# A change to a kernel

A Trainium2 kernel in Tile for eight cores. Each change is traced through the code before it is run; then its result is given, and at the end why.

## The inputs

From the reference program:

~~~python
kernel_name = 'mk_conv_seq_d1_conv_nhwc256_f00ea6'
~~~

The reference program's inputs, by name, type and shape, before any split over the cores:

~~~text
x: bfloat16 [16, 64, 64, 256]
L0_conv_qkv_w: bfloat16 [256, 768]
L0_conv_qkv_b: bfloat16 [768]
L0_conv_proj_w: bfloat16 [256, 256]
L0_conv_proj_b: bfloat16 [256]
L0_conv_n1_w: bfloat16 [256]
L0_conv_n1_b: bfloat16 [256]
L0_conv_n2_w: bfloat16 [256]
L0_conv_n2_b: bfloat16 [256]
L0_conv_mlp_w1: bfloat16 [256, 512]
L0_conv_mlp_b1: bfloat16 [512]
L0_conv_mlp_w2: bfloat16 [512, 256]
L0_conv_mlp_b2: bfloat16 [256]
~~~

## The kernel

This version passes the check below.

~~~python
import numpy as np
import concourse.bass as bass
import concourse.tile as tile
from concourse import mybir
from concourse.libnrt import ArmIdentity
from concourse.kernels.custom_comms.operand import get_peer_info
BF = mybir.dt.bfloat16
F32 = mybir.dt.float32
U16 = mybir.dt.uint16
ACT = mybir.ActivationFunctionType
ALU = mybir.AluOpType
POOL = mybir.EngineType.Pool
SP = mybir.EngineType.SP
NARM = 512
Q0 = [0, 9, 18, 27, 36, 45, 54]
QN = [9, 9, 9, 9, 9, 9, 10]
K0 = [0, 8, 17, 26, 35, 44, 53]
STYPE = [0, 1, 1, 1, 1, 1, 2]
SCALE = 32 ** -0.5
BIG = -30000.0
def input_shard_spec():
    return {"x": (("core_a", "core_b", "hbm"), None, None, None)}
def _rel(s, i):
    return min(max(i - 1, 0), 61) - K0[s]
def _mask_tables():
    left = np.zeros((128, 128), np.float32)
    for r in range(9):
        for a in range(11):
            for b in range(11):
                if not (r <= a <= r + 2):
                    left[r, a * 11 + b] = BIG
                if not (r <= b <= r + 2):
                    left[9 + r, a * 11 + b] = BIG
    offs = {}
    cols = []
    o = 0
    for ty, s in ((0, 0), (1, 1), (2, 6)):
        for blk in range(7):
            offs[(ty, blk)] = o
            for i in range(Q0[s], Q0[s] + QN[s]):
                for j in range(Q0[blk], Q0[blk] + QN[blk]):
                    v = np.zeros(32, np.float32)
                    v[_rel(s, i)] = 1.0
                    v[9 + _rel(blk, j)] = 1.0
                    cols.append(v)
                    o += 1
    right = np.stack(cols, axis=1)
    l4 = np.zeros((128, 128), np.float32)
    r4 = np.zeros((128, o), np.float32)
    for g in range(4):
        l4[32 * g:32 * g + 32] = left[:32]
        r4[32 * g:32 * g + 32] = right
    return l4, r4, offs, o
def kernel(tc, ins, outs):
    nc = tc.nc
    I = {k.replace("L0_conv_", ""): v for k, v in ins.items()}
    x2d = I["x"].rearrange("b h w c -> (b h w) c")
    out2d = outs[0].rearrange("b h w c -> (b h w) c")
    l4, r4, moffs, mtot = _mask_tables()
    l4_d = nc.inline_tensor(l4, name="mask_left")
    r4_d = nc.inline_tensor(r4, name="mask_right")
    eye_d = nc.inline_tensor(np.eye(128, dtype=np.float32), name="eye128")
    log2pa = {}
    for k in range(NARM):
        a = ArmIdentity(k, n=NARM)
        log2pa[(a.node_id_4, a.logical)] = a.pa
    from contextlib import ExitStack
    es = ExitStack()
    with es:
        sb = lambda name, bufs: es.enter_context(tc.sbuf_pool(name=name, bufs=bufs))
        es.enter_context(tc.manual_schedule(engines={mybir.EngineType.Activation, mybir.EngineType.PE}))
        cp = sb("const", 1)
        xp = sb("xp", 16)
        hp = sb("hp", 2)
        h2p = sb("h2p", 4)
        qkp = sb("qkp", 2)
        wp_ = sb("wp_", 2)
        vp = sb("vp", 2)
        pp = sb("pp", 2)
        rp = sb("rp", 2)
        tp = sb("tp", 2)
        up = sb("up", 3)
        gp = sb("gp", 4)
        op = sb("op", 2)
        sp = sb("sp", 2)
        psS = es.enter_context(tc.psum_pool(name="psS", bufs=1))
        psO = es.enter_context(tc.psum_pool(name="psO", bufs=1))
        psW = es.enter_context(tc.psum_pool(name="psW", bufs=3))
        xT = [[xp.tile([128, 2, 512], BF, name=f"xT{i}_{j}", tag="xT") for j in range(8)] for i in range(2)]
        def load(img):
            for j in range(8):
                nc.sync.dma_start_transpose(xT[img][j][:], x2d[img * 4096 + j * 512: img * 4096 + (j + 1) * 512, :])
        def const(shape, dt, name):
            return cp.tile(shape, dt, name=name)
        wqkv_raw = gp.tile([128, 2, 768], BF, name="wqkv_raw", tag="G")
        w1_raw = gp.tile([128, 2, 512], BF, name="w1_raw", tag="G")
        wqkv = const([128, 2, 768], BF, "wqkv")
        wp = const([128, 2, 256], BF, "wp")
        w1 = const([128, 2, 512], BF, "w1")
        w2 = const([128, 4, 256], BF, "w2")
        vecs = const([128, 18], BF, "vecs")
        vecf = const([128, 18], F32, "vecf")
        b1c = const([128, 4], BF, "b1c")
        b2b = const([128, 2, 256], BF, "b2b")
        ident = const([128, 128], BF, "ident")
        ml = const([128, 128], BF, "ml")
        mr = const([128, mtot], BF, "mr")
        ones = const([128, 32], BF, "ones")
        qkb = const([128, 2], F32, "qkb")
        pbe = const([128, 2], F32, "pbe")
        b1e = const([128, 4], F32, "b1e")
        vbb = const([128, 2], BF, "vbb")
        SET = "natural_log_exp_and_others"
        def load(img, js):
            for j in js:
                nc.sync.dma_start_transpose(xT[img][j][:], x2d[img * 4096 + j * 512: img * 4096 + (j + 1) * 512, :])
        load(0, range(2))
        nc.scalar.preload_act_table_set(SET)
        with nc.allow_non_contiguous_dma("small vectors"):
            vec = lambda nm, c, n, q: q.dma_start(vecs[:, c:c + n], I[nm].rearrange("(m p) -> p m", p=128))
            nc.scalar.dma_start(wqkv_raw[:], I["qkv_w"].rearrange("(k p) m -> p k m", p=128))
            vec("n1_w", 0, 2, nc.scalar)
            vec("n1_b", 2, 2, nc.scalar)
            vec("qkv_b", 8, 6, nc.scalar)
            load(0, range(2, 4))
            nc.gpsimd.dma_start(ml[:], l4_d[:])
            nc.gpsimd.dma_start(mr[:], r4_d[:])
            load(0, range(4, 8))
            vec("n2_w", 4, 2, nc.gpsimd)
            vec("n2_b", 6, 2, nc.gpsimd)
            vec("proj_b", 14, 2, nc.gpsimd)
            nc.gpsimd.dma_start(ident[:], eye_d[:])
            nc.sync.dma_start(wp[:], I["proj_w"].rearrange("(k p) m -> p k m", p=128))
            nc.sync.dma_start(w1_raw[:], I["mlp_w1"].rearrange("(k p) m -> p k m", p=128))
            nc.sync.dma_start(w2[:], I["mlp_w2"].rearrange("(k p) m -> p k m", p=128))
            nc.sync.dma_start(b1c[:], I["mlp_b1"].rearrange("(m p) -> p m", p=128))
            for t in range(2):
                nc.sync.dma_start(b2b[:, t, :], I["mlp_b2"][:].partition_broadcast(128))
        load(1, range(8))
        nc.vector.memset(ones[:], 1.0)
        def fold0():
            nc.vector.tensor_copy(vecf[:, 0:4], vecs[:, 0:4])
            nc.vector.tensor_copy(vecf[:, 8:14], vecs[:, 8:14])
            for k in range(2):
                nc.vector.tensor_scalar(wqkv[:, k, :], wqkv_raw[:, k, :], vecf[:, k:k + 1], None, op0=ALU.mult)
        def fold_bias(dst, w, m, src, add):
            pb = psW.tile([128, 512], F32, name="pw", tag="w")
            for k in range(2):
                nc.tensor.matmul(pb[:, 0:1], w[:, k, m * 128:(m + 1) * 128], src[k], start=(k == 0), stop=(k == 1))
            nc.vector.tensor_tensor(dst, pb[:, 0:1], add, op=ALU.add)
        def fold1():
            n1b = [vecs[:, 2 + k:3 + k] for k in range(2)]
            for m in range(2):
                fold_bias(qkb[:, m:m + 1], wqkv_raw, m, n1b, vecf[:, 8 + m:9 + m])
            for m in range(2):
                fold_bias(vbb[:, m:m + 1], wqkv_raw, 4 + m, n1b, vecf[:, 12 + m:13 + m])
        def fold2():
            nc.vector.tensor_copy(vecf[:, 4:8], vecs[:, 4:8])
            nc.vector.tensor_copy(vecf[:, 14:16], vecs[:, 14:16])
            for k in range(2):
                nc.vector.tensor_scalar(w1[:, k, :], w1_raw[:, k, :], vecf[:, 4 + k:5 + k], None, op0=ALU.mult)
            for m in range(2):
                fold_bias(pbe[:, m:m + 1], wp, m, [vbb[:, k:k + 1] for k in range(2)], vecf[:, 14 + m:15 + m])
            for m in range(4):
                fold_bias(b1e[:, m:m + 1], w1_raw, m, [vecs[:, 6 + k:7 + k] for k in range(2)], b1c[:, m:m + 1])
        class Asinh:
            def __init__(self, dst, src, before=None, eng=None):
                self.dst, self.src, self.before = dst, src, before
                self.eng = eng or nc.gpsimd
            def prep(self):
                if self.before:
                    self.before()
                self.u = up.tile([128, 2, 512], F32, name="u", tag="u")
                self.eng.tensor_tensor(self.u[:], self.src[:], self.src[:], op=ALU.mult)
            def ln(self):
                nc.scalar.activation(self.u[:], self.u[:], ACT.Ln, bias=1.0)
            def p1(self):
                self.ln()
                self.root()
            def root(self):
                u, x = self.u, self.src
                nc.scalar.activation(u[:], u[:], ACT.Exp, scale=0.5)
                sg = tp.tile([128, 2, 512], BF, name="sg", tag="sg")
                nc.vector.tensor_scalar(sg[:].bitcast(U16), x[:].bitcast(U16), 0x7FFF, None, op0=ALU.bitwise_and)
                nc.vector.tensor_tensor(u[:], sg[:], u[:], op=ALU.add)
            def p2(self):
                u, x = self.u, self.src
                sg = tp.tile([128, 2, 512], BF, name="sn", tag="sn", bufs=3)
                d = self.dst
                L = tp.tile([128, 2, 512], BF, name="L", tag="L")
                nc.scalar.activation(L[:], u[:], ACT.Ln)
                nc.vector.tensor_scalar(sg[:].bitcast(U16), x[:].bitcast(U16), 0x8000, 0x3F80, op0=ALU.bitwise_and, op1=ALU.bitwise_or)
                v = lambda t: t[:].rearrange("p k (r c) -> p k r c", c=64)
                self.eng.tensor_tensor(d, v(L), v(sg), op=ALU.mult)
        big = lambda nm: hp.tile([128, 64, 2, 64], BF, name=nm, tag="h")
        h1 = [big("h1")] * 2
        A = [big("A")] * 2
        H2 = {}
        G = {}
        def a1(img, j, eng=None):
            return Asinh(h1[img][:, 8 * j:8 * j + 8].rearrange("p r k c -> p k r c"), xT[img][j], eng=eng)
        def proj(img, j):
            for m in range(2):
                ps = psW.tile([128, 512], F32, name="pw", tag="w")
                for hh in range(2):
                    nc.tensor.matmul(ps[:].rearrange("p (r c) -> p r c", c=64), wp[:, hh, m * 128:(m + 1) * 128],
                                     A[img][:, 8 * j:8 * j + 8, hh, :], start=(hh == 0), stop=(hh == 1))
                xt = xT[img][j]
                nc.vector.scalar_tensor_tensor(xt[:, m, :], ps[:], pbe[:, m:m + 1], xt[:, m, :], op0=ALU.add, op1=ALU.add)
        def a2(img, j, eng=None):
            H2[img, j] = h = h2p.tile([128, 2, 512], BF, name=f"h2_{img}_{j}", tag="h2")
            return Asinh(h[:].rearrange("p k (r c) -> p k r c", c=64), xT[img][j], before=lambda: proj(img, j), eng=eng)
        def qkv(img, s):
            hv = h1[img]
            Kt = qkp.tile([128, 2, 7, 121], BF, name="Kt", tag="K")
            Qt = qkp.tile([128, 2, 640], BF, name="Qt", tag="Q")
            Vt = vp.tile([128, 7, 256], BF, name="Vt", tag="V")
            Wt = wp_.tile([128, 2, 7, 121], BF, name="Wt", tag="W")
            work = []
            def window(b):
                nc.gpsimd.tensor_copy(Wt[:, :, b, :].rearrange("p k (r c) -> p k r c", c=11),
                                      hv[:, K0[s]:K0[s] + 11, :, K0[b]:K0[b] + 11].rearrange("p r k c -> p k r c"))
            def kproj(hh, b0, nb):
                ps = psW.tile([128, 512], F32, name="pw", tag="w")
                for k in range(2):
                    nc.tensor.matmul(ps[:, :nb * 121], wqkv[:, k, (2 + hh) * 128:(3 + hh) * 128],
                                     Wt[:, k, b0:b0 + nb, :].rearrange("p b t -> p (b t)"), start=(k == 0), stop=(k == 1))
                nc.vector.tensor_copy(Kt[:, hh, b0:b0 + nb, :].rearrange("p b t -> p (b t)"), ps[:, :nb * 121])
            def qproj(hh, r0, nr):
                ps = psW.tile([128, 512], F32, name="pw", tag="w")
                for k in range(2):
                    nc.tensor.matmul(ps[:, :nr * 64].rearrange("p (r c) -> p r c", c=64), wqkv[:, k, hh * 128:(hh + 1) * 128],
                                     hv[:, Q0[s] + r0:Q0[s] + r0 + nr, k, :], start=(k == 0), stop=(k == 1))
                nc.vector.tensor_scalar(Qt[:, hh, r0 * 64:(r0 + nr) * 64], ps[:, :nr * 64], qkb[:, hh:hh + 1], None, op0=ALU.add)
            def vproj(b0, nb):
                ps = psW.tile([128, 512], F32, name="pw", tag="w")
                for b in range(nb):
                    for k in range(2):
                        nc.tensor.matmul(ps[:121, b * 256:(b + 1) * 256], Wt[:, k, b0 + b, :], wqkv[:, k, 512:768], start=(k == 0), stop=(k == 1))
                nc.vector.tensor_copy(Vt[:121, b0:b0 + nb, :], ps[:121, :nb * 256].rearrange("p (b c) -> p b c", b=nb))
            def w4():
                for b in range(7):
                    window(b)
            n2 = QN[s] - 5
            work = [w4,
                    lambda: (qproj(0, 0, 5), qproj(0, 5, n2)),
                    lambda: (qproj(1, 0, 5), qproj(1, 5, n2)),
                    lambda: (kproj(0, 0, 4), kproj(0, 4, 3)),
                    lambda: (vproj(0, 2), vproj(2, 2)),
                    lambda: (vproj(4, 2), vproj(6, 1)),
                    lambda: (kproj(1, 0, 4), kproj(1, 4, 3))]
            return (Qt, Kt, Vt), work
        class HG:
            def __init__(self, img, s, blocks, hhs, QKV):
                self.img, self.s, self.blocks, self.hhs = img, s, blocks, hhs
                self.Qt, self.Kt, self.Vt = QKV
                self.nr = QN[s]
                self.offs, o = {}, 0
                for b in blocks:
                    self.offs[b] = o
                    o += self.nr * QN[b]
                self.n = o
                self.m = o * len(hhs)
            def at(self, t, hh, g, lo, n):
                o = self.hhs.index(hh) * self.n + lo
                return t[:121, g, o:o + n]
            def scores(self):
                n, nr, offs = self.n, self.nr, self.offs
                mo = moffs[(STYPE[self.s], self.blocks[0])]
                Qv = self.Qt[:].rearrange("p h (r c) -> p h r c", c=64)
                self.S = S = psS.tile([128, 4, 512], F32, name="S", tag="S")
                for hh in self.hhs:
                    for g in range(4):
                        nc.tensor.matmul(self.at(S, hh, g, 0, n), ml[32 * g:32 * g + 18, :121], mr[32 * g:32 * g + 18, mo:mo + n],
                                         start=True, stop=False, tile_position=(32 * g, 0))
                    for b in self.blocks:
                        w = QN[b]
                        for g in range(4):
                            nc.tensor.matmul(self.at(S, hh, g, offs[b], nr * w),
                                             self.Kt[32 * g:32 * g + 32, hh, b, :],
                                             Qv[32 * g:32 * g + 32, hh, 0:nr, Q0[b]:Q0[b] + w],
                                             start=False, stop=(b == self.blocks[-1]), tile_position=(32 * g, 0))
            def exp(self):
                self.P = P = pp.tile([128, 4, 243], BF, name="P", tag="P")
                nc.scalar.activation(P[:121, :, :self.m], self.S[:121, :, :self.m], ACT.Exp, scale=SCALE)
            def pv(self):
                n, nr, offs, P = self.n, self.nr, self.offs, self.P
                self.O = O = psO.tile([128, 512], F32, name="O", tag="O")
                for e, hh in enumerate(self.hhs):
                    for g in range(4):
                        nc.tensor.matmul(O[32 * g:32 * g + 32, 256 + e * n:256 + e * n + n], ones[:121, :32], self.at(P, hh, g, 0, n),
                                         start=True, stop=True, tile_position=(0, 32 * g))
                for e, hh in enumerate(self.hhs):
                    for b in self.blocks:
                        w = QN[b]
                        for g in range(4):
                            nc.tensor.matmul(O[32 * g:32 * g + 32, e * n + offs[b]:e * n + offs[b] + nr * w],
                                             self.Vt[:121, b, hh * 128 + 32 * g:hh * 128 + 32 * g + 32],
                                             self.at(P, hh, g, offs[b], nr * w),
                                             start=True, stop=True, tile_position=(0, 32 * g))
            def norm_ln(self):
                n = self.n * len(self.hhs)
                self.r = rp.tile([128, 256], F32, name="r", tag="r")
                nc.scalar.activation(self.r[:, :n], self.O[:, 256:256 + n], ACT.Ln)
            def norm(self):
                self.norm_ln()
                self.norm_out()
            def norm_out(self):
                n, nr, s, O, r = self.n * len(self.hhs), self.nr, self.s, self.O, self.r
                nc.scalar.activation(r[:, :n], r[:, :n], ACT.Exp, scale=-1.0)
                rows = A[self.img][:, Q0[s]:Q0[s] + nr]
                b0, w = self.blocks[0], QN[self.blocks[0]]
                if len(self.hhs) == 2:
                    dst = rows[:, :, :, Q0[b0]:Q0[b0] + w].rearrange("p r h c -> p h r c")
                    src = lambda t: t[:, :n].rearrange("p (h r c) -> p h r c", h=2, c=w)
                else:
                    nb = len(self.blocks)
                    dst = rows[:, :, self.hhs[0], Q0[b0]:Q0[b0] + nb * w].rearrange("p r (b c) -> p b r c", c=w)
                    src = lambda t: t[:, :n].rearrange("p (b r c) -> p b r c", b=nb, c=w)
                nc.vector.tensor_tensor(dst, src(O), src(r), op=ALU.mult)
        def head_groups(img, s, QKV):
            step = 3 if QN[s] == 9 else 2
            out = [HG(img, s, list(range(b, b + step)), [hh], QKV) for hh in range(2) for b in range(0, 6, step)]
            return out + [HG(img, s, [6], [0, 1], QKV)]
        def mlp1(img, j):
            g = gp.tile([128, 4, 512], BF, name="G", tag="G")
            h2 = H2[img, j]
            for m in range(4):
                if m == 3:
                    ps = psO.tile([128, 512], F32, name="O", tag="O")
                else:
                    ps = psW.tile([128, 512], F32, name="pw", tag="w")
                for k in range(2):
                    nc.tensor.matmul(ps[:], w1[:, k, m * 128:(m + 1) * 128], h2[:, k, :], start=(k == 0), stop=(k == 1))
                nc.scalar.activation(g[:, m, :], ps[:], ACT.Gelu, bias=b1e[:, m:m + 1])
            G[img, j] = g
        def gelu_batch(img, js):
            nc.scalar.preload_act_table_set("gelu_and_others")
            for j in js:
                mlp1(img, j)
            nc.scalar.preload_act_table_set(SET)
        left = [16]
        opened = []
        OT = {}
        def open_send():
            st = sp.tile([128, 7, 1024], BF, name="st", tag="st")
            cm = tc.collective(replica_groups=[list(range(8))], shared_outs=[st[:]], sems=1, alternate_barrier_sems=True)
            opened.append((cm, cm.__enter__(), st))
        def mlp2(img, j, i):
            if i == 0:
                open_send()
                OT[img, j] = op.tile([128, 1024], BF, name="ot", tag="ot")
            ot = OT[img, j]
            g, xt = G[img, j], xT[img][j]
            ps = psW.tile([128, 512], F32, name="pw", tag="w")
            for t in range(2):
                tt = 2 * i + t
                for k in range(4):
                    nc.tensor.matmul(ps[:, t * 256:(t + 1) * 256], g[:, k, tt::4], w2[:, k, :], start=(k == 0), stop=False)
                for c in range(2):
                    nc.tensor.matmul(ps[:, t * 256 + c * 128:t * 256 + (c + 1) * 128],
                                     xt[:, c, tt::4], ident[:], start=False, stop=(c == 1))
            nc.vector.tensor_tensor(ot[:, i * 512:(i + 1) * 512], ps[:], b2b[:].rearrange("p t c -> p (t c)"), op=ALU.add)
            if i == 1:
                send(img, j * 512, ot)
        def send(img, tok, ot):
            dst = lambda q: out2d[(q * 2 + img) * 4096 + tok:(q * 2 + img) * 4096 + tok + 512, :].rearrange("(p t) c -> p (t c)", t=4)
            cm, cc, st = opened.pop()
            sem = cc.sems[0]
            for arm in tc.SwitchCoreId([POOL, SP], n=NARM):
                r = arm.logical % 8
                base = arm.logical - r
                root = log2pa[(arm.node_id_4, base)]
                if r != 0:
                    pi = get_peer_info(arm.pa, root)
                    cc.remote_dma(st[:, r - 1, :], ot[:], remote_sem=sem, pid=pi.peer_pid,
                                  routing_id=pi.peer_routing_id, dma_engine_mask=pi.peer_dma_mask)
                else:
                    tot = sum(bin(get_peer_info(log2pa[(arm.node_id_4, base + q)], arm.pa).peer_dma_mask).count("1") for q in range(1, 8))
                    cc.wait_entry_barrier(synchronizes=[st[:]])
                    cc.wait_inc(sem, tot, acquire=[st[:]])
                    nc.sync.dma_start(dst(0), ot[:])
                    for q in range(1, 8):
                        nc.sync.dma_start(dst(q), st[:, q - 1, :])
            cm.__exit__(None, None, None)
        au = [a1(0, j, nc.vector) for j in range(4)]
        au[0].prep()
        au[0].p1()
        au[1].prep()
        au[1].p1()
        au[0].p2()
        au[1].p2()
        fold0()
        fold1()
        nxt, work = qkv(0, 0)
        for w in work[:4]:
            w()
        au[2].prep()
        au[2].p1()
        au[3].prep()
        au[3].p1()
        cur = head_groups(0, 0, nxt)
        cur[0].scores()
        for w in work[4:]:
            w()
        au[2].p2()
        plan_a2 = {1 + j: [(0, j)] for j in range(6)}
        plan_a2[7] = [(0, 6), (0, 7)]
        for j in range(6):
            plan_a2[8 + j] = [(1, j)]
        gelu_after = {4: (0, range(0, 4)), 7: (0, range(4, 8)), 10: (1, range(0, 3)), 12: (1, range(3, 5))}
        pcs = []
        prev = None
        pend = au[3]
        ahead = a1(0, 4)
        ahead.prep()
        for g in range(14):
            img, s = divmod(g, 7)
            if g == 1:
                fold2()
            after, wq = [], []
            if g + 1 < 14:
                nxt, work = qkv(*divmod(g + 1, 7))
                work[0]()
                wq = work[1:]
                after = head_groups(*divmod(g + 1, 7), nxt)
            N = len(cur)
            pos = [0, 1, 2, 3, 4] if N == 5 else [0, 1, 3, 4, 6]
            fills = [[] for _ in range(N)]
            mine = [a2(i, j) for i, j in plan_a2.get(g, [])]
            u1, ahead = ahead, None
            if u1:
                fills[pos[0]] += [u1.ln, u1.root]
            if pend:
                fills[pos[1]].append(pend.p2)
            pend = None
            if len(mine) == 2:
                fills[pos[2]] += [mine[0].ln, mine[0].root]
                fills[pos[3]] += [u1.p2, mine[1].ln, mine[1].root]
                fills[pos[4]].append(mine[0].p2)
                pend = mine[1]
            else:
                if u1:
                    fills[pos[2]].append(u1.p2)
                if mine:
                    fills[pos[3]] += [mine[0].ln, mine[0].root]
                    pend = mine[0]
            wslots = [[] for _ in range(N)]
            for i, w in enumerate(wq):
                wslots[i * (N - 1) // len(wq)].append(w)
            quota = -(-len(pcs) // (min([b for b in gelu_after if b >= g], default=13) - g + 1))
            for i in range(N):
                hg = cur[i]
                hg.exp()
                if i + 1 < N:
                    cur[i + 1].scores()
                elif after:
                    after[0].scores()
                if prev:
                    prev.norm_ln()
                if i == pos[2] and len(mine) == 2:
                    mine[1].prep()
                if prev and fills[i]:
                    fills[i].pop(0)()
                if prev:
                    prev.norm_out()
                for f in fills[i]:
                    f()
                for w in wslots[i][:1]:
                    w()
                hg.pv()
                prev = hg
                for w in wslots[i][1:]:
                    w()
                if i == pos[0] and mine:
                    mine[0].prep()
                if pcs and quota > 0 and (i > 0 or quota >= N):
                    mlp2(*pcs.pop(0))
                    quota -= 1
                if i == N - 1 and g < 11:
                    ahead = a1((g + 5) // 8, (g + 5) % 8)
                    ahead.prep()
            cur = after
            if g in gelu_after or g == 13:
                prev.norm()
                prev = None
            if g in gelu_after:
                if pend:
                    pend.p2()
                pend = None
                im, js = gelu_after[g]
                gelu_batch(im, js)
                pcs += [(im, j, i) for j in js for i in range(2)]
        tail = [a2(1, 6, nc.vector), a2(1, 7, nc.vector)]
        tail[0].prep()
        pend.p2()
        tail[0].ln()
        tail[1].prep()
        tail[0].root()
        tail[1].ln()
        while pcs:
            mlp2(*pcs.pop(0))
        tail[1].root()
        tail[0].p2()
        tail[1].p2()
        nc.scalar.preload_act_table_set("gelu_and_others")
        mlp1(1, 5)
        mlp1(1, 6)
        mlp2(1, 5, 0)
        mlp2(1, 5, 1)
        mlp1(1, 7)
        for j in (6, 7):
            for i in range(2):
                mlp2(1, j, i)
~~~

## The check

Each version is built for the chip and then run in the instruction-level simulator with its race detector on. The run must end, and the outputs must be finite and agree with the reference within bounds. A version can fail by a data race, a semaphore race, a deadlock, NaN or inf, wrong values, a read of memory that it has not written, or a refusal by the build. The simulator fills memory that was never written with NaN and refuses most reads of bytes that still belong to an earlier tile. Tile gives a tile its slot at its first write; tiles of one tag take their slots in the order in which the code first writes them, while other ready work may be reordered; a deadlock over slots is found when the kernel is built.

## Change 1, to the kernel above

~~~diff
--- before.py
+++ after.py
@@ -71,16 +71,17 @@
         es.enter_context(tc.manual_schedule(engines={mybir.EngineType.Activation, mybir.EngineType.PE}))
         cp = sb("const", 1)
         xp = sb("xp", 16)
-        hp = sb("hp", 2)
+        hp = sb("hp", 1)
+        h1p = sb("h1p", 3)
         h2p = sb("h2p", 4)
         qkp = sb("qkp", 2)
-        wp_ = sb("wp_", 2)
         vp = sb("vp", 2)
+        dp = es.enter_context(tc.tile_pool(name="dp", bufs=1, space=bass.MemoryType.DRAM))
         pp = sb("pp", 2)
         rp = sb("rp", 2)
         tp = sb("tp", 2)
         up = sb("up", 3)
-        gp = sb("gp", 4)
+        gp = sb("gp", 3)
         op = sb("op", 2)
         sp = sb("sp", 2)
         psS = es.enter_context(tc.psum_pool(name="psS", bufs=1))
@@ -186,19 +187,26 @@
             def p2(self):
                 u, x = self.u, self.src
                 sg = tp.tile([128, 2, 512], BF, name="sn", tag="sn", bufs=3)
-                d = self.dst
+                d = self.dst()
                 L = tp.tile([128, 2, 512], BF, name="L", tag="L")
                 nc.scalar.activation(L[:], u[:], ACT.Ln)
                 nc.vector.tensor_scalar(sg[:].bitcast(U16), x[:].bitcast(U16), 0x8000, 0x3F80, op0=ALU.bitwise_and, op1=ALU.bitwise_or)
                 v = lambda t: t[:].rearrange("p k (r c) -> p k r c", c=64)
                 self.eng.tensor_tensor(d, v(L), v(sg), op=ALU.mult)
-        big = lambda nm: hp.tile([128, 64, 2, 64], BF, name=nm, tag="h")
-        h1 = [big("h1")] * 2
+        big = lambda nm: hp.tile([128, 64, 2, 64], BF, name=nm)
+        Qi, Ki = big("Qi"), big("Ki")
+        H1 = {}
+        Vd = [dp.tile([4096, 256], BF, name=f"Vd{i}") for i in range(2)]
         A = [big("A")] * 2
         H2 = {}
         G = {}
+        def chunk_out(store, img, j, pool, nm):
+            def make():
+                store[img, j] = h = pool.tile([128, 2, 512], BF, name=nm, tag=nm)
+                return h[:].rearrange("p k (r c) -> p k r c", c=64)
+            return make
         def a1(img, j, eng=None):
-            return Asinh(h1[img][:, 8 * j:8 * j + 8].rearrange("p r k c -> p k r c"), xT[img][j], eng=eng)
+            return Asinh(chunk_out(H1, img, j, h1p, "h1"), xT[img][j], eng=eng)
         def proj(img, j):
             for m in range(2):
                 ps = psW.tile([128, 512], F32, name="pw", tag="w")
@@ -208,52 +216,45 @@
                 xt = xT[img][j]
                 nc.vector.scalar_tensor_tensor(xt[:, m, :], ps[:], pbe[:, m:m + 1], xt[:, m, :], op0=ALU.add, op1=ALU.add)
         def a2(img, j, eng=None):
-            H2[img, j] = h = h2p.tile([128, 2, 512], BF, name=f"h2_{img}_{j}", tag="h2")
-            return Asinh(h[:].rearrange("p k (r c) -> p k r c", c=64), xT[img][j], before=lambda: proj(img, j), eng=eng)
-        def qkv(img, s):
-            hv = h1[img]
-            Kt = qkp.tile([128, 2, 7, 121], BF, name="Kt", tag="K")
-            Qt = qkp.tile([128, 2, 640], BF, name="Qt", tag="Q")
-            Vt = vp.tile([128, 7, 256], BF, name="Vt", tag="V")
-            Wt = wp_.tile([128, 2, 7, 121], BF, name="Wt", tag="W")
-            work = []
-            def window(b):
-                nc.gpsimd.tensor_copy(Wt[:, :, b, :].rearrange("p k (r c) -> p k r c", c=11),
-                                      hv[:, K0[s]:K0[s] + 11, :, K0[b]:K0[b] + 11].rearrange("p r k c -> p k r c"))
-            def kproj(hh, b0, nb):
+            return Asinh(chunk_out(H2, img, j, h2p, "h2"), xT[img][j], before=lambda: proj(img, j), eng=eng)
+        def qkv(img, j):
+            h = H1[img, j]
+            Vst = vp.tile([128, 4, 256], BF, name="Vst", tag="Vst")
+            def vproj(i):
+                ps = psW.tile([128, 512], F32, name="pw", tag="w")
+                for t in range(2):
+                    for k in range(2):
+                        nc.tensor.matmul(ps[:, t * 256:(t + 1) * 256], h[:, k, (2 * i + t) * 128:(2 * i + t + 1) * 128],
+                                         wqkv[:, k, 512:768], start=(k == 0), stop=(k == 1))
+                nc.vector.tensor_copy(Vst[:, 2 * i:2 * i + 2, :], ps[:].rearrange("p (t c) -> p t c", t=2))
+                if i == 1:
+                    nc.sync.dma_start(Vd[img][j * 512:(j + 1) * 512, :].rearrange("(t p) c -> p t c", p=128), Vst[:])
+            def proj_to(dst, m, bias):
                 ps = psW.tile([128, 512], F32, name="pw", tag="w")
                 for k in range(2):
-                    nc.tensor.matmul(ps[:, :nb * 121], wqkv[:, k, (2 + hh) * 128:(3 + hh) * 128],
-                                     Wt[:, k, b0:b0 + nb, :].rearrange("p b t -> p (b t)"), start=(k == 0), stop=(k == 1))
-                nc.vector.tensor_copy(Kt[:, hh, b0:b0 + nb, :].rearrange("p b t -> p (b t)"), ps[:, :nb * 121])
-            def qproj(hh, r0, nr):
-                ps = psW.tile([128, 512], F32, name="pw", tag="w")
-                for k in range(2):
-                    nc.tensor.matmul(ps[:, :nr * 64].rearrange("p (r c) -> p r c", c=64), wqkv[:, k, hh * 128:(hh + 1) * 128],
-                                     hv[:, Q0[s] + r0:Q0[s] + r0 + nr, k, :], start=(k == 0), stop=(k == 1))
-                nc.vector.tensor_scalar(Qt[:, hh, r0 * 64:(r0 + nr) * 64], ps[:, :nr * 64], qkb[:, hh:hh + 1], None, op0=ALU.add)
-            def vproj(b0, nb):
-                ps = psW.tile([128, 512], F32, name="pw", tag="w")
-                for b in range(nb):
-                    for k in range(2):
-                        nc.tensor.matmul(ps[:121, b * 256:(b + 1) * 256], Wt[:, k, b0 + b, :], wqkv[:, k, 512:768], start=(k == 0), stop=(k == 1))
-                nc.vector.tensor_copy(Vt[:121, b0:b0 + nb, :], ps[:121, :nb * 256].rearrange("p (b c) -> p b c", b=nb))
-            def w4():
-                for b in range(7):
-                    window(b)
-            n2 = QN[s] - 5
-            work = [w4,
-                    lambda: (qproj(0, 0, 5), qproj(0, 5, n2)),
-                    lambda: (qproj(1, 0, 5), qproj(1, 5, n2)),
-                    lambda: (kproj(0, 0, 4), kproj(0, 4, 3)),
-                    lambda: (vproj(0, 2), vproj(2, 2)),
-                    lambda: (vproj(4, 2), vproj(6, 1)),
-                    lambda: (kproj(1, 0, 4), kproj(1, 4, 3))]
-            return (Qt, Kt, Vt), work
+                    nc.tensor.matmul(ps[:], wqkv[:, k, m * 128:(m + 1) * 128], h[:, k, :], start=(k == 0), stop=(k == 1))
+                d = dst[:, 8 * j:8 * j + 8, m % 2, :]
+                p = ps[:].rearrange("p (r c) -> p r c", c=64)
+                if bias:
+                    nc.vector.tensor_scalar(d, p, qkb[:, m:m + 1], None, op0=ALU.add)
+                else:
+                    nc.vector.tensor_copy(d, p)
+            return [lambda: vproj(0), lambda: vproj(1), lambda: proj_to(Ki, 2, False), lambda: proj_to(Ki, 3, False),
+                    lambda: proj_to(Qi, 0, True), lambda: proj_to(Qi, 1, True)]
+        def windows(img, s):
+            Kt = qkp.tile([128, 2, 7, 121], BF, name="Kt", tag="K")
+            Vt = vp.tile([128, 7, 256], BF, name="Vt", tag="V")
+            vd = Vd[img][:].rearrange("(r c) d -> r c d", c=64)
+            for b in range(7):
+                nc.sync.dma_start(Vt[:121, b, :], vd[K0[s]:K0[s] + 11, K0[b]:K0[b] + 11, :])
+            for b in range(7):
+                nc.gpsimd.tensor_copy(Kt[:, :, b, :].rearrange("p k (r c) -> p k r c", c=11),
+                                      Ki[:, K0[s]:K0[s] + 11, :, K0[b]:K0[b] + 11].rearrange("p r k c -> p k r c"))
+            return head_groups(img, s, (Kt, Vt))
         class HG:
             def __init__(self, img, s, blocks, hhs, QKV):
                 self.img, self.s, self.blocks, self.hhs = img, s, blocks, hhs
-                self.Qt, self.Kt, self.Vt = QKV
+                self.Kt, self.Vt = QKV
                 self.nr = QN[s]
                 self.offs, o = {}, 0
                 for b in blocks:
@@ -267,7 +268,6 @@
             def scores(self):
                 n, nr, offs = self.n, self.nr, self.offs
                 mo = moffs[(STYPE[self.s], self.blocks[0])]
-                Qv = self.Qt[:].rearrange("p h (r c) -> p h r c", c=64)
                 self.S = S = psS.tile([128, 4, 512], F32, name="S", tag="S")
                 for hh in self.hhs:
                     for g in range(4):
@@ -278,7 +278,7 @@
                         for g in range(4):
                             nc.tensor.matmul(self.at(S, hh, g, offs[b], nr * w),
                                              self.Kt[32 * g:32 * g + 32, hh, b, :],
-                                             Qv[32 * g:32 * g + 32, hh, 0:nr, Q0[b]:Q0[b] + w],
+                                             Qi[32 * g:32 * g + 32, Q0[self.s]:Q0[self.s] + nr, hh, Q0[b]:Q0[b] + w],
                                              start=False, stop=(b == self.blocks[-1]), tile_position=(32 * g, 0))
             def exp(self):
                 self.P = P = pp.tile([128, 4, 243], BF, name="P", tag="P")
@@ -334,9 +334,9 @@
                     nc.tensor.matmul(ps[:], w1[:, k, m * 128:(m + 1) * 128], h2[:, k, :], start=(k == 0), stop=(k == 1))
                 nc.scalar.activation(g[:, m, :], ps[:], ACT.Gelu, bias=b1e[:, m:m + 1])
             G[img, j] = g
-        def gelu_batch(img, js):
+        def gelu_batch(chunks):
             nc.scalar.preload_act_table_set("gelu_and_others")
-            for j in js:
+            for img, j in chunks:
                 mlp1(img, j)
             nc.scalar.preload_act_table_set(SET)
         left = [16]
@@ -392,26 +392,37 @@
         au[1].p2()
         fold0()
         fold1()
-        nxt, work = qkv(0, 0)
-        for w in work[:4]:
+        w0, w1_ = qkv(0, 0), qkv(0, 1)
+        for w in w0[:2] + w1_[:2] + w0[2:] + w1_[2:4]:
+            w()
+        cur = windows(0, 0)
+        for w in w1_[4:]:
             w()
         au[2].prep()
-        au[2].p1()
+        au[2].ln()
+        au[2].root()
         au[3].prep()
-        au[3].p1()
-        cur = head_groups(0, 0, nxt)
         cur[0].scores()
-        for w in work[4:]:
+        au[2].p2()
+        au[3].ln()
+        au[3].root()
+        for w in qkv(0, 2):
             w()
-        au[2].p2()
+        au[3].p2()
+        parts = {}
+        def qkv_part(g, i):
+            if i == 0:
+                parts[g] = qkv((g + 3) // 8, (g + 3) % 8)
+            parts[g][i]()
         plan_a2 = {1 + j: [(0, j)] for j in range(6)}
         plan_a2[7] = [(0, 6), (0, 7)]
         for j in range(6):
             plan_a2[8 + j] = [(1, j)]
-        gelu_after = {4: (0, range(0, 4)), 7: (0, range(4, 8)), 10: (1, range(0, 3)), 12: (1, range(3, 5))}
+        gelu_after = {3: [(0, 0), (0, 1), (0, 2)], 6: [(0, 3), (0, 4), (0, 5)], 8: [(0, 6), (0, 7), (1, 0)],
+                      11: [(1, 1), (1, 2), (1, 3)], 13: [(1, 4), (1, 5)]}
         pcs = []
         prev = None
-        pend = au[3]
+        pend = None
         ahead = a1(0, 4)
         ahead.prep()
         for g in range(14):
@@ -419,11 +430,9 @@
             if g == 1:
                 fold2()
             after, wq = [], []
-            if g + 1 < 14:
-                nxt, work = qkv(*divmod(g + 1, 7))
-                work[0]()
-                wq = work[1:]
-                after = head_groups(*divmod(g + 1, 7), nxt)
+            c = g + 3
+            if c < 16:
+                wq = [lambda i=i: qkv_part(g, i) for i in range(6)]
             N = len(cur)
             pos = [0, 1, 2, 3, 4] if N == 5 else [0, 1, 3, 4, 6]
             fills = [[] for _ in range(N)]
@@ -447,11 +456,13 @@
                     pend = mine[0]
             wslots = [[] for _ in range(N)]
             for i, w in enumerate(wq):
-                wslots[i * (N - 1) // len(wq)].append(w)
+                wslots[min(i // 2, N - 1) if g < 13 else 0].append(w)
             quota = -(-len(pcs) // (min([b for b in gelu_after if b >= g], default=13) - g + 1))
             for i in range(N):
                 hg = cur[i]
                 hg.exp()
+                if i == N - 2 and g < 13:
+                    after = windows(*divmod(g + 1, 7))
                 if i + 1 < N:
                     cur[i + 1].scores()
                 elif after:
@@ -488,26 +499,21 @@
                 if pend:
                     pend.p2()
                 pend = None
-                im, js = gelu_after[g]
-                gelu_batch(im, js)
-                pcs += [(im, j, i) for j in js for i in range(2)]
+                gelu_batch(gelu_after[g])
+                pcs += [(im, j, i) for im, j in gelu_after[g] for i in range(2)]
         tail = [a2(1, 6, nc.vector), a2(1, 7, nc.vector)]
         tail[0].prep()
-        pend.p2()
+        tail[1].prep()
         tail[0].ln()
-        tail[1].prep()
+        tail[1].ln()
         tail[0].root()
-        tail[1].ln()
+        tail[1].root()
         while pcs:
             mlp2(*pcs.pop(0))
-        tail[1].root()
         tail[0].p2()
         tail[1].p2()
         nc.scalar.preload_act_table_set("gelu_and_others")
-        mlp1(1, 5)
         mlp1(1, 6)
-        mlp2(1, 5, 0)
-        mlp2(1, 5, 1)
         mlp1(1, 7)
         for j in (6, 7):
             for i in range(2):
~~~

### Trace

1. Hunks in order.
- Pools: `hp` goes to one buffer, `h1p` (3) is new, `wp_` goes, DRAM pool `dp` appears, `gp` drops from 4 to 3.
- `p2` calls `self.dst()`. `h1` is replaced by full-image `Qi` and `Ki`, a dict `H1`, DRAM tiles `Vd0` and `Vd1`, and `chunk_out`.
- `qkv` works per 512-token chunk; `windows` builds `Kt` and `Vt`; scores read `Qi`.
- `gelu_batch` takes pairs. The prologue, `gelu_after`, work slots, window point and tail are reordered.

2. Space. `big` passes only `name=nm`. The constants use the same form in a one-buffer pool and stay separate, so Qi, Ki and A get a slot each.
- Tile sizes: a `big` is 64·2·64·2 = 16384 bytes, three make 49152. xp 32768, constants about 13600, h1p 6144, h2p 8192, K 6776, V 7168, Vst 4096, pp 3888, rp 2048, tp 14336, up 12288, gp 12288, op 4096, sp 28672.
- The sum is about 205500 bytes, or 200.7 KiB. The Trainium skill's SBUF page gives about 208 KiB usable on trn2. It fits with some 7 KiB over. PSUM stays 4+1+3 = 8 banks.

3. Is H1 written before it is read?
- Prologue: `au[0].p2()` and `au[1].p2()` precede `qkv(0, 0), qkv(0, 1)`; `au[2].p2()` precedes `qkv(0, 2)`; `au[3].p2()` precedes the loop.
- Trip g=0 uses chunk 3 while `u1.p2` writes chunk 4. Trip g=7 uses chunk 10 and writes 11 in `fills[pos[3]]`. Trip g=12 uses chunk 15, written at g=11 (made by `g < 11` at g=10).
- Three slots: chunk g+4 reuses that of g+1, whose parts ran at g-2. In the prologue chunk 3 reuses chunk 0, fully consumed by then.

4. Are Ki and Vd complete when `windows` runs?
- windows(0,0) needs rows 0..10, chunks 0 and 1; the K parts and all V parts precede it, and `w1_[4:]` supplies Q before the scores.
- Parts fall in slots `min(i // 2, N - 1)` = 0,0,1,1,2,2. `windows` comes at i = N-2, which is 3 or 5, after slot 2 is fully run.
- g=0: windows(0,1), rows 8..18, chunk 2 done. g=5: windows(0,6), rows 53..63, chunk 7 done at g=4. g=6: windows(1,0) needs chunks 8 and 9; 9 is made in this same trip at i=0..2, window at i=5.
- g=7: rows 8..18 of image 1 need chunk 10, made at i=0..2, window at 3. g=12: rows 53..63 need chunk 15, made in this trip. All precede in code order, which Tile's dependency tracking follows.

5. Do both images sharing one `Qi` and `Ki` overwrite live rows? Chunk 8 writes rows 0..7 at g=5, while scores of s=5 and 6 read Q rows 45..63 and windows(0,6) reads K rows 53..63. Chunk 9 writes rows 8..15 at g=6. From g=7, image 0 has no scores or windows left. V has a tile for each image. No live row is hit.

6. V layout. `h[:, k, (2 * i + t) * 128:...]` puts token 128·(2i+t)+p on partition p; the store uses `"(t p) c -> p t c"`, so row j·512+128t+p is right. `"(r c) d -> r c d"` with 11 by 11 slices yields rows a·11+b, the mask's and Kt's order. The store runs only at i==1, after both Vst halves. Partitions 121..127 of Vt are never read, as `Vt[:121` is used.

7. The load itself: `nc.sync.dma_start(Vt[:121, b, :], vd[K0[s]:K0[s] + 11, K0[b]:K0[b] + 11, :])`. The destination is [121,256], the source [11,11,256]; counts agree at 30976, ranks do not.
- The source's outer dims step 16384 and 256 elements, so they cannot merge. Would the destination be split into 11×11 partitions? The Trainium skill's DMA page warns that a later SBUF dim stepping partitions mis-addresses.
- As printed, the SBUF side keeps 121 in dim 0. The same page takes the two sides' slowest dims separately in choosing k (here 11 divides 11 and 121) and reports measured copies with the sides' dims split differently. Whether the builder demands equal ranks is not in the printed lines; this remains the chief doubt. Runs are 512 bytes contiguous, no cast.

8. G slots: three, first held by `wqkv_raw` and `w1_raw`, read last in fold1 and fold2 (g=1).
- The batch at g=3 takes three. Its six pieces: quota 2 at g=4,5,6, empty before the batch at 6. Then quota 3 at g=7 and 8; 2 at 9,10,11; 3 at 12 and 13.
- With N ≥ 5, the i>0 condition leaves at least four places, enough for three. At 13 two tiles, pieces drained by `while pcs`; (1,6) takes the third slot, (1,7) a drained one. No cycle.

9. H2 readiness. (0,2) is pend at g=3 and its `pend.p2()` precedes the batch. At g=8, (0,6) and (0,7) have finished, and pend is (1,0). At g=11, pend (1,3); at g=13, pend (1,5), matching `13: [(1, 4), (1, 5)]`. So dropping `pend.p2()` in the tail is matched. At most three h2 live in four slots.

10. u slots, three. At g=1, ahead and mine, later pend. At g=2, pend, ahead and mine[0] make three; pend's `p2` at pos[1] comes before the next `prep`. At g=7 pend is None, and ahead, mine[0], mine[1] make three; u1 and mine[0] finish before `ahead.prep()`. Tail: two.
- O: one bank; the batch at 13 follows `prev.norm()`, so mlp1's m==3 tile finds it free.

11. Kt and Vt have two slots: g+1's first write reuses g-1's, whose last score and `pv` lie in trip g-1. Vst has two, each freed by its store. P, S and `pw` keep their order.

12. SP now carries Vd traffic among the root's `cc.wait_inc` waits. Root's wait k needs the peers' send k, and they depend on root only through the entry signal of k, opened earlier at `open_send()`. Every core follows the same order, so no circle appears. The collective's internals are not printed.

13. Operands: `proj_to` moves [128,8,64] PSUM to bf16 SBUF on VectorE with one PSUM input. `vproj` runs its two groups one after the other in a bank, so the second `start` clears only finished bits. Qi's score operand has [32, nr, w], inside one row group. Gpsimd copies SBUF only. Closures: `lambda i=i` runs within its own trip, so `g` holds.

14. Weighing. Order, slots and layouts close. The riskiest access is the Vt load from Vd; its data order is closed by the i==1 store preceding `windows`, while its unequal ranks are only supported by the separate treatment of the two sides. A refusal there ranks first among the remaining risks. The forecast is a pass.

Verdict before the run: it passes the check (chance of passing: 70 in 100).

### Result

The version passed the check.

## Why change 1 passed

A near version read memory that it had not written, or went out of bounds:

~~~text
concourse.bass_interp.WorkerFailure: Worker process crashed during simulation: 1 (exit code 1), 2 (exit code 1), 3 (exit code 1), 4 (exit code 1), 5 (exit code 1), 6 (exit code 1), 7 (exit code 1), 8 (exit code 1)
Worker 1 raised RuntimeError: Attempt to read data for sbuf tensor h1_225 (id: 46) accessed memory that's potentially conflicting with
- h1_222 (line 204, id: 43)
(The other workers' errors are in this exception's `raised`, and on stderr.)
~~~

From that version to this one:

~~~diff
--- before.py
+++ after.py
@@ -188,5 +188,5 @@
                 u, x = self.u, self.src
                 sg = tp.tile([128, 2, 512], BF, name="sn", tag="sn", bufs=3)
-                d = self.dst
+                d = self.dst()
                 L = tp.tile([128, 2, 512], BF, name="L", tag="L")
                 nc.scalar.activation(L[:], u[:], ACT.Ln)
@@ -201,7 +201,11 @@
         H2 = {}
         G = {}
+        def chunk_out(store, img, j, pool, nm):
+            def make():
+                store[img, j] = h = pool.tile([128, 2, 512], BF, name=nm, tag=nm)
+                return h[:].rearrange("p k (r c) -> p k r c", c=64)
+            return make
         def a1(img, j, eng=None):
-            H1[img, j] = h = h1p.tile([128, 2, 512], BF, name="h1", tag="h1")
-            return Asinh(h[:].rearrange("p k (r c) -> p k r c", c=64), xT[img][j], eng=eng)
+            return Asinh(chunk_out(H1, img, j, h1p, "h1"), xT[img][j], eng=eng)
         def proj(img, j):
             for m in range(2):
@@ -213,6 +217,5 @@
                 nc.vector.scalar_tensor_tensor(xt[:, m, :], ps[:], pbe[:, m:m + 1], xt[:, m, :], op0=ALU.add, op1=ALU.add)
         def a2(img, j, eng=None):
-            H2[img, j] = h = h2p.tile([128, 2, 512], BF, name=f"h2_{img}_{j}", tag="h2")
-            return Asinh(h[:].rearrange("p k (r c) -> p k r c", c=64), xT[img][j], before=lambda: proj(img, j), eng=eng)
+            return Asinh(chunk_out(H2, img, j, h2p, "h2"), xT[img][j], before=lambda: proj(img, j), eng=eng)
         def qkv(img, j):
             h = H1[img, j]
@@ -406,4 +409,10 @@
         for w in qkv(0, 2):
             w()
+        au[3].p2()
+        parts = {}
+        def qkv_part(g, i):
+            if i == 0:
+                parts[g] = qkv((g + 3) // 8, (g + 3) % 8)
+            parts[g][i]()
         plan_a2 = {1 + j: [(0, j)] for j in range(6)}
         plan_a2[7] = [(0, 6), (0, 7)]
@@ -414,5 +423,5 @@
         pcs = []
         prev = None
-        pend = au[3]
+        pend = None
         ahead = a1(0, 4)
         ahead.prep()
@@ -424,5 +433,5 @@
             c = g + 3
             if c < 16:
-                wq = qkv(c // 8, c % 8)
+                wq = [lambda i=i: qkv_part(g, i) for i in range(6)]
             N = len(cur)
             pos = [0, 1, 2, 3, 4] if N == 5 else [0, 1, 3, 4, 6]
~~~

At g=0 the loop starts to project chunk c = g + 3 = 3 in work slot 0, so `vproj(0)` and `vproj(1)` read the h1 tile of `au[3]` at i=0. The version writes it first: `au[3].p2()` stands before the loop and `pend = None`. Later chunks hold too: `u1.p2` in trip g writes chunk g+4, which trip g+1 reads.

The near version kept `pend = au[3]`. That p2 came from `fills[pos[1]]`, at i=1, after the two V projections of i=0. The tile had no slot of its own yet. With three buffers chunk 3 falls on chunk 0's slot, which fits the message: a read of h1_225 conflicting with h1_222. By the second diff's numbering, line 204 of that version is the `tile` call in `a1`. The two names and the two ids are each three apart, as for the first and last of the four consecutive `a1` calls in `au`, chunks 0 and 3; every other `a1` call has many tiles made between it and the next.

The kernel before change 1 also had `pend = au[3]`. There h1 was one full-image tile, and chunk 3's rows 24..31 were first needed by `qkv(0, 2)` (rows 17..27), in trip g=1.

The rule, a tile's bytes must be written before most reads of them, comes from the check's text and the message.

On a chip. No chip run of this version is shown, and a pass in the simulator leaves that open.

The trace in hindsight. Step 3 decided it: it places `au[3].p2()` before the loop, the very line the near version lacked.

Step 12 is false in "the root's `cc.wait_inc` waits": by default wait_inc executes nothing and holds no engine. Later accesses of `st`, here the seven SP reads of `st[:, q - 1, :]`, wait for the count.

Step 7 left the builder's view of unequal DMA ranks open; the pass settles that it accepts them. Its support was thin: the page's case with sides split differently was DRAM to DRAM and timed out. Step 12 rested on unprinted collective internals. The recounted space total, quotas and row ranges hold.

To carry over. When a full-image tile becomes rotating per-chunk tiles, check that each deferred write of a chunk comes, in code order, before the first slot that reads that chunk, starting with the first loop trip.
